# A change to a kernel

A Trainium2 kernel in raw Bass. Each change is traced through the code before it is run; then its result is given, and at the end why.

## The inputs

From the reference program:

~~~python
kernel_name = 'mk_xattn_ffn_d1_seqx_r4_3e3110'
~~~

The reference program's inputs, by name, type and shape:

~~~text
x: float32 [1, 2048, 256]
ctx_1024: float32 [1, 1601, 256]
L0_xattn_Wq: float32 [256, 256]
L0_xattn_bq: float32 [256]
L0_xattn_Wk: float32 [256, 256]
L0_xattn_bk: float32 [256]
L0_xattn_Wv: float32 [256, 256]
L0_xattn_bv: float32 [256]
L0_xattn_Wo: float32 [256, 256]
L0_xattn_bo: float32 [256]
L0_ffn_W_in: float32 [256, 1024]
L0_ffn_b_in: float32 [1024]
L0_ffn_W_out: float32 [1024, 256]
L0_ffn_b_out: float32 [256]
~~~

## The kernel

This version passes the check below. Parts that the changes do not touch are left out, as marked.

~~~python
import concourse.bass as bass
from concourse import mybir
from contextlib import ExitStack
import numpy as np
T = 2048
TC = 1601
D = 256
FF = 1024
NA, NB = 128, 16
NS, NG, NJ = 64, 16, 4
NM = 32
TOPK = int(2 * np.log(T))
AF = TC // NB
def shape_tables():
# ... lines 15 to 20 left out
    U = np.zeros((NS, NM, NB, 2))
    V = np.zeros((NS, NM, NB, 2))
# ... lines 23 to 44 left out
    UR, UI, W = np.zeros_like(U), np.zeros_like(U), np.zeros_like(V)
# ... lines 46 to 53 left out
    out = {
# ... lines 55 to 58 left out
        "FR": np.concatenate([F.reshape(NA, NG, NJ, 2).transpose(2, 1, 3, 0).reshape(NS, 256), np.zeros((64, 256))], 0),
        "J": np.repeat(np.eye(NJ), NM, axis=0),
        "JT": np.concatenate([np.repeat(np.eye(NJ), NM, axis=0).T, np.zeros((124, 128))], 0),
# ... lines 62 to 67 stand in the diff
    for k, x in out.items():
        at[k] = (pos, pos + x.shape[1])
        pos += x.shape[1]
    return np.concatenate(list(out.values()), 1).astype(np.float32), at, ind.reshape(1, -1).astype(np.float32)
def build(nc, x, ctx_in, wq, wk, wvT, wo, winT, wout, cols, rows, tab, indrow, out, at):
    f32, bf16, f16 = mybir.dt.float32, mybir.dt.bfloat16, mybir.dt.float16
    ALU, ACT, AX = mybir.AluOpType, mybir.ActivationFunctionType, mybir.AxisListType
    MAGIC = 12582912.0
    TAKEN, PAST = -3.3e38, -3.0e38
    NCONST = tab.shape[1]
    es = ExitStack()
    with es:
        SL = 4096
        arena = es.enter_context(nc.sbuf_tensor("arena", [128, 9 * SL], f32))
        def slot(n, cols=SL, skip=0):
            return arena[:, n * SL + skip:n * SL + skip + cols]
        xs = slot(0)
        cx = slot(1)
        xh = slot(2)
        xt = slot(3)
        BU = slot(4, 2048).rearrange("p (g c) -> p g c", g=NG)
        NM_ = slot(4, 2048, 2048).rearrange("p (g c) -> p g c", g=NG)
        indb = slot(4, 2048, 2048)
        ct = slot(5)
        kt = slot(6)
        qt = slot(7)
        wraw = slot(8)
        H = arena[:, 1 * SL:5 * SL].rearrange("p (f t) -> p f t", f=8)
        Hhi = arena[:, 6 * SL:8 * SL].bitcast(f16).rearrange("p (f t) -> p f t", f=8)
        Hlo5 = slot(5).bitcast(f16).rearrange("p (f t) -> p f t", f=4)
        Hlo8 = slot(8).bitcast(f16).rearrange("p (f t) -> p f t", f=4)
        yhi = slot(5, 2048).bitcast(bf16).rearrange("p (h t) -> p h t", h=2)
        ylo = slot(5, 2048, 2048).bitcast(bf16).rearrange("p (h t) -> p h t", h=2)
        def sb(name, shape, dt=f32):
            return es.enter_context(nc.sbuf_tensor(name, shape, dt))
        tabs = sb("tabs", [128, NCONST])
        def tb(name, p=128):
            return tabs[0:p, at[name][0]:at[name][1]]
        def tb3(name):
            return tb(name).rearrange("p (g c) -> p g c", g=NG)
# ... lines 108 to 110 left out
        bvb = sb("bvb", [128, 2, 128])
        winq = sb("winq", [128, 2, FF], bf16)
        woutq = sb("woutq", [128, 8, D], f16)
# ... lines 114 to 140 stand in the diff
        ss1, ss2 = small(8), small(8)
        ym, hm, am, yb, hb = small(4), small(16), small(1), small(1), small(1)
        ysc, hsc, sc1, sc2 = small(1), small(1), small(8), small(1)
        a1, a2, a3 = small(1, 1), small(1, 1), small(1, 1)
        ones = sb("ones", [128, 128])
        identb = sb("identb", [128, 128], bf16)
        ps = es.enter_context(nc.psum_tensor("ps", [128, 8, 512], f32))
        def sem(name):
            return es.enter_context(nc.semaphore(name))
# ... lines 150 to 178 stand in the diff
            "KP": lambda i: [(S["kt_ready"], i + 1)],
            "XD": lambda i: [(S["xt_a" if i % 2 == 0 else "xt_d"], i // 2 + 1)],
# ... lines 181 to 187 left out
            "ME": lambda i: [(S["mean_ready"], 1)],
            "VF": lambda i: [(S["vv_ready"], i + 1)],
# ... lines 190 to 207 stand in the diff
        def filled(eng, stage, i):
            eng.wait_ge(S["pe"], nth[stage, i] + 1)
        def take_bank(pe, stage, i):
            n = nth[stage, i]
            if n >= 8:
                prev, k = order[n - 8]
                for s, v in emptied[prev](k):
                    pe.wait_ge(s, v)
            return ps[:, n % 8, :]
        block = es.enter_context(nc.Block())
        @block.sync
        def _(sp):
# ... lines 220 to 227 left out
            x3 = x[0].rearrange("(a b) d -> a (b d)", b=NB)
            for i in range(4):
                sp.dma_start(xs[:, 1024 * i:1024 * i + 1024], x3[:, 1024 * i:1024 * i + 1024]).then_inc(ld_xs[i], 16)
            sp.dma_start(indb, indrow[0:1, :].to_broadcast([128, 2048])).then_inc(S["ld_ind"], 16)
            sp.dma_start(wq_s[:], wq.rearrange("(h p) n -> p h n", p=128)).then_inc(S["ld_wq"], 16)
            sp.dma_start(wvT_s[:], wvT.rearrange("(h p) n -> p h n", p=128)).then_inc(S["ld_wv"], 16)
            sp.dma_start(wo_s[:], wo.rearrange("(h p) n -> p h n", p=128)).then_inc(S["ld_wv"], 16)
            sp.dma_start(tabs[:, at["UT"][0]:NCONST], tab[:, at["UT"][0]:NCONST]).then_inc(S["ld_tab"], 16)
            sp.dma_start(rowv[:], rows[0:1, :].to_broadcast([128, 2 * D])).then_inc(S["ld_row"], 16)
            sp.dma_start(wraw[:, 0:2048].rearrange("p (f d) -> p f d", f=8),
                         winT.rearrange("(f p) d -> p f d", p=128)).then_inc(S["ld_win"], 16)
            sp.dma_start(wraw[:, 2048:4096].rearrange("p (f d) -> p f d", f=8),
# ... lines 240 to 260 stand in the diff
        def _(pool):
# ... lines 262 to 268 stand in the diff
            pool.wait_ge(S["ld_tab"], 16)
            g.tensor_copy(identb[:], tb("I")).then_inc(S["identb_ready"], 1)
            pool.wait_ge(S["identb_ready"], 1)
            for j in range(NJ):
                q = slice(32 * j, 32 * j + 32)
                g.tensor_copy(BU[q, :, q], tb3("UT")[q]).then_inc(S["bu_ready"], 1)
# ... lines 275 to 277 left out
            x3 = xs.rearrange("p (b d) -> p b d", b=NB)
            g.tensor_tensor(x3, x3, rowv[:, 0:D].unsqueeze(1).to_broadcast([128, NB, D]), ALU.add).then_inc(S["xb_ready"], 1)
            pool.wait_ge(S["xb_ready"], 1)
# ... lines 281 to 290 stand in the diff
            return v[:, 4 * bq:4 * bq + 4]
        @block.scalar
        def _(act):
            a = nc.scalar
            linked = [0]
            def link(ins_):
                linked[0] += 1
                ins_.then_inc(S["act_link"], 1)
                act.wait_ge(S["act_link"], linked[0])
# ... lines 300 to 311 left out
            for i in range(8):
# ... lines 313 to 320 left out
                else:
                    a.copy(dst, src).then_inc(S["qt_ready"], 1)
            for i in range(4):
                filled(act, "GR", i)
                for j in (0, 1):
                    q = slice(32 * j, 32 * j + 32)
                    ins_ = a.copy(gram[q, 4 * i:4 * i + 4, :],
                                  bank("GR", i).rearrange("p (g c) -> p g c", g=4)[q, :, q])
                ins_.then_inc(S["gram_a"], 1)
            filled(act, "WVO", 0)
            a.copy(wvo[:].rearrange("p h n -> p (h n)"), bank("WVO", 0)).then_inc(S["wvo_ready"], 1)
            filled(act, "BVO", 0)
# ... lines 333 to 366 stand in the diff
                c, f = n // 8, n % 8
# ... lines 368 to 378 stand in the diff
            linked = [0]
            def link(ins_):
                linked[0] += 1
                ins_.then_inc(S["dve_link"], 1)
                dve.wait_ge(S["dve_link"], linked[0])
            x3 = xs.rearrange("p (b d) -> p b d", b=NB)
# ... lines 385 to 400 left out
            def newton(lo, hi):
                r, n_, w = rs[:, lo:hi], nt[:, lo:hi], mv[:, lo:hi, 1]
                link(v.tensor_tensor(n_, r, r, ALU.mult))
                link(v.scalar_tensor_tensor(out=n_, in0=w, scalar=1e-5, in1=n_, op0=ALU.add, op1=ALU.mult))
                link(v.tensor_scalar(n_, n_, -0.5, 1.5, ALU.mult, ALU.add))
                link(v.tensor_tensor(r, r, n_, ALU.mult))
# ... lines 407 to 451 left out
            link(v.tensor_tensor(pr1, bank("UU", 0).rearrange("p (g c) -> p g c", g=NG), tb3("U"), ALU.mult))
# ... lines 453 to 455 left out
            def vproj(i):
                filled(dve, "VP", i)
                for k in range(2):
                    gg = 2 * i + k
                    ins_ = v.scalar_tensor_tensor(out=xh[:, 256 * gg:256 * gg + 256], in0=bvo[:],
                                                  scalar=tb("IND")[:, gg:gg + 1],
                                                  in1=bank("VP", i)[:, 256 * k:256 * k + 256],
# ... lines 463 to 499 stand in the diff
            link(v.tensor_tensor(pr2, tb3("W"), r2.unsqueeze(2).to_broadcast([128, NG, 32]), ALU.mult))
            dve.wait_ge(S["nz_ready"], 1)
            for j in range(NJ):
                q = slice(32 * j, 32 * j + 32)
# ... lines 504 to 539 stand in the diff
            link(v.reduce_max(a2, bank("AM1", 0)[0:1, 0:128], AX.X))
            v.tensor_scalar(a2, a2, 1e-8, None, ALU.max).then_inc(S["a1_ready"], 1)
# ... lines 542 to 546 left out
            v.tensor_scalar(sc1, wx, yb, None, ALU.mult).then_inc(S["ysc_ready"], 1)
            dve.wait_ge(S["yt_ready"], 8)
            yt3 = qt.rearrange("p (h t) -> p h t", h=2)
            def y_round(c):
                v.tensor_scalar(scr[:, c, :].rearrange("p (h t) -> p h t", h=2), yt3[:, :, 512 * c:512 * c + 512],
                                ysc, MAGIC, ALU.mult, ALU.add).then_inc(S["yu_ready"], 1)
            y_round(0)
            for c in range(4):
# ... lines 555 to 564 stand in the diff
                ins_ = v.tensor_reduce(hm[:, n:n + 1], H[:, f:f + 2, 512 * c:512 * c + 512], AX.XY, ALU.max,
                                       apply_absolute_value=True)
            link(ins_)
            v.reduce_max(am, hm, AX.X).then_inc(S["hm_ready"], 1)
# ... lines 569 to 572 left out
            link(v.tensor_copy(hb, bank("HM2", 0)[:, 0:1]))
            link(v.reciprocal(hsc, hb))
# ... lines 575 to 610 stand in the diff
            F = tb("F")
            def done(ins_):
                ins_.then_inc(S["pe"], 1)
# ... lines 614 to 636 left out
            for i in range(8):
# ... lines 638 to 641 left out
                for k in range(4):
                    b = 4 * bq + k
                    last = t.matmul(o[:, 128 * k:128 * k + 128], xh[:, 256 * b + 128 * h:256 * b + 128 * h + 128],
# ... lines 645 to 647 left out
            pe.wait_ge(S["xt_a"], 4)
            pe.wait_ge(S["xt_d"], 4)
            for i in range(8):
                h, c = i // 4, i % 4
                o = take_bank(pe, "QP", i)
# ... lines 653 to 669 stand in the diff
            for h in range(2):
                for k in range(2):
                    last = t.matmul(o[:, 256 * h:256 * h + 256], wvT_s[:, k, 128 * h:128 * h + 128], wo_s[:, k, :],
                                    start=(k == 0), stop=(k == 1))
            done(last)
            pe.wait_ge(S["bvb_ready"], 1)
            o = take_bank(pe, "BVO", 0)
# ... lines 677 to 682 stand in the diff
            o = take_bank(pe, "UU", 0)
            for g in range(NG):
                last = t.matmul(o[:, 32 * g:32 * g + 32], BU[:, g, :], gram[:, g, :], start=True, stop=True)
            done(last)
            def vproj(i):
                o = take_bank(pe, "VP", i)
                for m in range(2):
                    for k in range(2):
                        c0 = 2048 * k + 128 * (2 * i + m)
                        last = t.matmul(o[:, 256 * m:256 * m + 256], ct[:, c0:c0 + 128], wvo[:, k, :],
                                        start=(k == 0), stop=(k == 1))
                done(last)
            pe.wait_ge(S["wvo_ready"], 1)
            vproj(0)
            vproj(1)
# ... lines 698 to 714 stand in the diff
                    g = 2 * i + m
# ... lines 716 to 721 stand in the diff
            pe.wait_ge(S["wg_ready"], 1)
            o = take_bank(pe, "WG2", 0)
            done(t.matmul(o[:, 0:1], ones[0:1, :], a1, start=True, stop=True))
            for h in range(2):
                o = take_bank(pe, "WB", h).bitcast(bf16)
# ... lines 727 to 748 stand in the diff
                    g = 2 * i + m
# ... lines 750 to 762 stand in the diff
                        b = 2 * i + m
                        last = t.transpose(o[:, 256 * h + 128 * m:256 * h + 128 * m + 128],
                                           kt[:, 256 * b + 128 * h:256 * b + 128 * h + 128], tb("I"))
                done(last)
            pe.wait_ge(S["am_ready"], 1)
            o = take_bank(pe, "AM1", 0)
            done(t.transpose(o[0:1, 0:128], am, tb("I")))
            pe.wait_ge(S["a1_ready"], 1)
            o = take_bank(pe, "AM2", 0)
            done(t.matmul(o[:, 0:1], ones[0:1, :], a2, start=True, stop=True))
            pe.wait_ge(S["winq_ready"], 2)
            for n in range(32):
                c, f = n // 8, n % 8
                if f == 0:
                    pe.wait_ge(S["yq_ready"], c + 1)
                o = take_bank(pe, "M1", n)
                first = True
                for k in range(2):
                    for part in (yhi, ylo):
                        last = t.matmul(o, winq[:, k, 128 * f:128 * f + 128], part[:, k, 512 * c:512 * c + 512],
# ... lines 783 to 786 left out
            o = take_bank(pe, "HM1", 0)
            done(t.transpose(o[0:1, 0:128], am, tb("I")))
# ... lines 789 to 805 stand in the diff
    from concourse.bass_utils import run_bass_kernel_spmd
    def cols(v):
# ... lines 808 to 824 left out
~~~

## The check

Each version is built for the chip and then run in the instruction-level simulator with its race detector on. The run must end, and the outputs must be finite and agree with the reference within bounds. A version can fail by a data race, a semaphore race, a deadlock, NaN or inf, wrong values, a read of memory that it has not written, or a refusal by the build. The simulator fills memory that was never written with NaN and refuses most reads of bytes that still belong to an earlier tile. The race detector takes semaphore waits and drains, with what follows from them, as order. Queue order serves between TensorE's matmuls and transposes, except in the row-tile case below; on another engine it does not order a compute instruction's write after an earlier compute instruction's read, whatever the distance. It also counts as data races, when nothing orders them, two engines on one PSUM bank and 32-partition quadrant, reads included; two matmuls from different row tiles of one tiling mode into one bank and quadrant; and two Pool instructions in which different Q7 cores both read or both write the same 16 partitions, the cores being counted from each operand's start partition. A wait on an engine's compute instruction covers its earlier compute instructions. Most reads of SBUF or PSUM bytes last written under another tensor's name are refused, padding included.

## Change 1, to the kernel above

~~~diff
--- before.py
+++ after.py
@@ -62,6 +62,8 @@
         "UR": by_row(UR), "UI": by_row(UI), "V": by_row(V), "W": by_row(W),
         "FT": F.transpose(1, 2, 0).reshape(128, NA),
         "I": np.eye(128),
+        "L": np.triu(np.ones((128, 128)), 1),
+        "DK": np.concatenate([np.kron(np.eye(NB), np.ones((1, NB))), np.zeros((112, 256))], 0),
         "FS": F.reshape(NA, NG, NJ, 2).transpose(0, 3, 2, 1).reshape(NA, 128),
     }
     at, pos = {}, 0
@@ -114,27 +116,33 @@
         colv = sb("colv", [128, 14])
         rowv = sb("rowv", [128, 2 * D])
         scr = sb("scr", [128, 4, 1024])
-        winq_t = scr[:, 2, :].bitcast(bf16).rearrange("p (f d) -> p f d", f=8)
+        scr16 = scr[:].rearrange("p n c -> p (n c)").bitcast(mybir.dt.int16)\
+                      .rearrange("p (n c two) -> p n c two", n=4, two=2)[:, :, :, 0]
+        winq_t = wraw[:, 0:1024].bitcast(bf16).rearrange("p (f d) -> p f d", f=8)
         wtmp = scr[:, 3, 0:D]
         gram = scr[:, 0, 0:512].rearrange("p (g c) -> p g c", g=NG)
         pr1 = scr[:, 0, 512:1024].rearrange("p (g c) -> p g c", g=NG)
         pr2 = scr[:, 1, 0:512].rearrange("p (g c) -> p g c", g=NG)
         in4 = scr[0:NJ, 1, 512:1024]
-        rowA, rowB = slot(6, T + 8)[0:1], slot(7, T + 8)[0:1]
         ins = sb("ins", [NS, NM])
-        sm = sb("sm", [128, 512])
+        sm = sb("sm", [128, 640])
         sq = [0]
         def small(n, p=128):
             sq[0] += n
             return sm[0:p, sq[0] - n:sq[0]]
-        eps, one, negM = small(1), small(1), small(1)
+        eps, one, posM = small(1), small(1), small(1)
         bq128 = small(2)
         st = small(96).rearrange("p (b k) -> p b k", b=NB)
         mv = small(32).rearrange("p (b k) -> p b k", b=NB)
-        sd, rs, nt = small(16), small(16), small(16)
-        ab, mean, sel, ex, wu, wn = (small(16) for _ in range(6))
-        negmx, zr, rz = small(1), small(1), small(1)
-        m8a, m8b = small(8), small(8)
+        sd, rs, nt, nmr = small(16), small(16), small(16), small(16)
+        warm = small(2)
+        ab, mean, ex, wn, eq, pre, gone = (small(16) for _ in range(7))
+        negmx, zr, rz, eqrow, neq = (small(1) for _ in range(5))
+        m16 = small(16, NB)
+        v16, exv, eqv = small(16), small(16), small(16)
+        cand = scr[0:NB, 2, 0:256]
+        left = scr[0:NB, 2, 256:256 + 128]
+        left2 = scr[:, 2, 512:512 + 256]
         r1, r2 = small(16), small(16)
         wx, wm, wom = small(8), small(8), small(8)
         rf, wg, rwg = small(8), small(1), small(1)
@@ -150,29 +158,27 @@
         names = ("ld_F ld_wk ld_ind ld_wq ld_x ld_tab ld_wv ld_win ld_wout ld_col ld_row "
                  "pe dve_link act_link pool_const bu_ready xb_ready x2b_ready nz_ready "
                  "xh_ready kt_ready qt_ready wvo_ready bvo_ready bvb_ready gram_a gram_d ab_ready p2_ready in4_ready "
-                 "ins_in mean_ready row_in row_ready sel_in mx_ready ex_ready zr_ready wn_ready "
-                 "w1_ready w4_in vh_ready vv_ready w2_ready nm_d nm_p os_a os_d x2_ready sd_ready "
-                 "var_ready y_ready yt_ready am_ready a1_ready ysc_ready wintq_ready winq_ready "
+                 "ins_in mean_ready cand_ready v16_ready ex_ready zr_ready eq_ready wn_ready "
+                 "w1_ready w4_in vh_ready vv_ready w2_ready nm_ready os_a os_d x2_ready sd_ready "
+                 "var_ready st_ready rs_ready y_a y_d yt_ready am_ready a1_ready ysc_ready wintq_ready winq_ready "
                  "wom_ready wg_ready rf_ready yu_ready yhi_ready yq_ready h_ready hm_ready ha_ready hsc_ready "
-                 "hu_ready hp_ready hhi_ready hq_ready o_ready out_done ct_a ct_d xt_a xt_d bq_ready past_ready identb_ready").split()
+                 "hu_ready hp_ready hhi_ready hq_ready o_ready out_done ct_a ct_d xt_a xt_d bq_ready identb_ready").split()
         S = {n: sem(n) for n in names}
         ld_ctx = [sem(f"ld_ctx{i}") for i in range(5)]
         ld_xs = [sem(f"ld_x{i}") for i in range(4)]
         spec_in = [sem(f"spec_in{i}") for i in range(8)]
-        out_sem = [sem(f"out{i}") for i in range(8)]
+        spec_sw = [sem(f"spec_sw{i}") for i in range(4)]
         order = []
         order += [("CD", i) for i in range(8)] + [("KP", i) for i in range(8)]
         order += [("XD", i) for i in range(8)] + [("QP", i) for i in range(8)]
-        order += [("GR", i) for i in range(4)] + [("WVO", 0), ("BVO", 0), ("UU", 0)]
-        order += [("VP", i) for i in range(0, 2)] + [("IN", 0)]
-        order += [("VP", i) for i in range(2, 6)] + [("ME", 0)]
-        order += [("VP", i) for i in range(6, 8)] + [("VF", i) for i in range(8)]
-        order += [("WG1", 0), ("WG2", 0), ("WB", 0), ("WB", 1)]
-        order += [("MX", 0), ("ZZ", 0), ("W1", 0), ("W2", 0)]
+        order += [("WVO", 0), ("BVO", 0)] + [("GR", i) for i in range(4)] + [("UU", 0)]
+        order += [("VP", 0), ("VP", 1), ("IN", 0), ("VP", 2), ("VP", 3), ("ME", 0), ("TM", 0), ("VP", 4), ("BC", 0)]
+        order += [("VP", 5), ("EQ", 0), ("VP", 6), ("W1", 0), ("VP", 7), ("VF", 0), ("VF", 1), ("W2", 0)]
+        order += [("VF", i) for i in range(2, 8)] + [("WG1", 0), ("WG2", 0), ("WB", 0), ("WB", 1)]
         order += [("OO", i) for i in range(8)] + [("IV", i) for i in range(8)]
         order += [("TY", i) for i in range(8)] + [("AM1", 0), ("AM2", 0)]
         order += [("M1", i) for i in range(32)] + [("HM1", 0), ("HM2", 0)]
-        order += [("M2", i) for i in range(8)]
+        order += [("M2", i) for i in range(16)]
         nth = {u: n for n, u in enumerate(order)}
         emptied = {
             "CD": lambda i: [(S["ct_a" if i % 2 == 0 else "ct_d"], i // 2 + 1)],
@@ -190,18 +196,20 @@
             "WG1": lambda i: [(S["wg_ready"], 1)],
             "WG2": lambda i: [(S["rf_ready"], 1)],
             "WB": lambda i: [(S["winq_ready"], i + 1)],
-            "MX": lambda i: [(S["ex_ready"], 1)],
-            "ZZ": lambda i: [(S["wn_ready"], 1)],
+            "TM": lambda i: [(S["cand_ready"], 1)],
+            "BC": lambda i: [(S["v16_ready"], 1)],
+            "EQ": lambda i: [(S["wn_ready"], 1)],
             "W1": lambda i: [(S["w1_ready"], 1)],
             "W2": lambda i: [(S["w2_ready"], 1)],
             "OO": lambda i: [(S["os_a" if i % 2 == 0 else "os_d"], i // 2 + 1)],
-            "IV": lambda i: [(S["x2_ready"], i + 1)],
+            "IV": lambda i: [(S["x2_ready"], i + 1), (S["st_ready"], i + 1)],
             "TY": lambda i: [(S["yt_ready"], i + 1)],
             "AM1": lambda i: [(S["a1_ready"], 1)],
             "AM2": lambda i: [(S["ysc_ready"], 1)],
             "M1": lambda i: [(S["h_ready"], i + 1)],
             "HM1": lambda i: [(S["ha_ready"], 1)],
             "HM2": lambda i: [(S["hsc_ready"], 1)],
+            "M2": lambda i: [(S["o_ready"], i + 1)],
         }
         def bank(stage, i):
             return ps[:, nth[stage, i] % 8, :]
@@ -240,21 +248,17 @@
                          wout.rearrange("(f p) d -> p f d", p=128)).then_inc(S["ld_wout"], 16)
             sp.wait_ge(S["in4_ready"], 1)
             sp.dma_start(ins[:], in4.rearrange("j (g c) -> j g c", g=NG)).then_inc(S["ins_in"], 16)
-            sp.wait_ge(S["mean_ready"], 1)
-            sp.dma_start(rowA[:, 0:T].rearrange("o (a b) -> o a b", b=NB), mean).then_inc(S["row_in"], 16)
-            sp.wait_ge(S["row_ready"], 1)
-            sp.dma_start(sel, rowA[:, 0:T].rearrange("o (a b) -> o a b", b=NB)).then_inc(S["sel_in"], 16)
             sp.wait_ge(S["w1_ready"], 1)
             sp.dma_start(in4.rearrange("j (g c) -> j g c", g=NG), ins[:]).then_inc(S["w4_in"], 16)
             os3 = cx.rearrange("p (g c) -> p g c", g=NG)
             or3 = ct.rearrange("p (b c) -> p b c", b=NB)
             for i in range(8):
                 sp.wait_ge(S["os_a" if i % 2 == 0 else "os_d"], i // 2 + 1)
-                for g in (2 * i, 2 * i + 1):
+                for g in (2 * i, 2 * i + 1) if i % 2 else (2 * i,):
                     sp.dma_start(or3[8 * g:8 * g + 8], os3[:, g, :]).then_inc(spec_in[i], 16)
             o3 = out[0].rearrange("(a b) d -> a (b d)", b=NB)
             for i in range(8):
-                sp.wait_ge(S["o_ready"], i + 1)
+                sp.wait_ge(S["o_ready"], 2 * i + 2)
                 sp.dma_start(o3[:, 512 * i:512 * i + 512], xs[:, 512 * i:512 * i + 512]).then_inc(S["out_done"], 16)
             sp.wait_ge(S["out_done"], 8 * 16)
         @block.gpsimd
@@ -262,7 +266,7 @@
             g = nc.gpsimd
             g.memset(ones[:], 1.0)
             g.memset(one, 1.0)
-            g.memset(negM, -MAGIC)
+            g.memset(posM, MAGIC)
             g.memset(eps, 1e-5)
             g.memset(BU, 0.0).then_inc(S["pool_const"], 1)
             pool.wait_ge(S["pool_const"], 1)
@@ -281,10 +285,13 @@
             pool.wait_ge(S["kt_ready"], 8)
             g.memset(NM_, 0.0).then_inc(S["nz_ready"], 1)
             pool.wait_ge(S["nz_ready"], 1)
-            pool.wait_ge(S["gram_a"], 4)
-            g.memset(rowA[:, T:T + 8], PAST).then_inc(S["past_ready"], 1)
-            pool.wait_ge(S["past_ready"], 1)
-            pool.wait_ge(S["y_ready"], 4)
+            for i in range(0, 8, 2):
+                pool.wait_ge(S["os_a"], i // 2 + 1)
+                gg = 2 * i + 1
+                g.dma_start(ct[8 * gg:8 * gg + 8, :].rearrange("p (b c) -> p b c", b=NB),
+                            cx.rearrange("p (g c) -> p g c", g=NG)[:, gg, :]).then_inc(spec_sw[i // 2], 16)
+            pool.wait_ge(S["y_a"], 4)
+            pool.wait_ge(S["y_d"], 4)
             g.tensor_tensor(x3, x3, rowv[:, D:2 * D].unsqueeze(1).to_broadcast([128, NB, D]), ALU.add).then_inc(S["x2b_ready"], 1)
         def spread(buf, h, bq):
             v = buf[:, h * 2048:(h + 1) * 2048].rearrange("p (s b r) -> p b s r", b=NB, r=2)
@@ -333,34 +340,54 @@
             a.copy(bvo[:], bank("BVO", 0)[:, 0:D]).then_inc(S["bvo_ready"], 1)
             filled(act, "IN", 0)
             a.copy(in4, bank("IN", 0)[0:NJ, :]).then_inc(S["in4_ready"], 1)
+            a.activation(warm[:, 0:1], one, ACT.Exp)
+            act.wait_ge(S["v16_ready"], 1)
+            link(a.mul(negmx, v16[:, 0:1], -1.0))
+            a.activation(exv[:, 0:TOPK], v16[:, 0:TOPK], ACT.Exp, bias=negmx, accum_out=zr)
+            a.activation(ex, mean, ACT.Exp, bias=negmx).then_inc(S["ex_ready"], 1)
+            filled(act, "W1", 0)
+            act.wait_ge(S["ins_in"], 16)
+            a.copy(ins[:].rearrange("s (b r) -> s r b", r=2), bank("W1", 0)[0:NS, 0:32].rearrange("s (r b) -> s r b", r=2))\
+             .then_inc(S["w1_ready"], 1)
             for i in range(8):
                 filled(act, "VF", i)
                 a.copy(xt[:, 512 * i:512 * i + 512], bank("VF", i)).then_inc(S["vv_ready"], 1)
             for i in range(2):
                 filled(act, "WB", i)
                 a.copy(winq[:, i, :], bank("WB", i).bitcast(bf16)).then_inc(S["winq_ready"], 1)
-            filled(act, "MX", 0)
-            link(a.mul(negmx, bank("MX", 0)[:, 0:1], -1.0))
-            a.activation(ex, mean, ACT.Exp, bias=negmx).then_inc(S["ex_ready"], 1)
-            filled(act, "W1", 0)
-            act.wait_ge(S["ins_in"], 16)
-            a.copy(ins[:].rearrange("s (b r) -> s r b", r=2), bank("W1", 0)[0:NS, 0:32].rearrange("s (r b) -> s r b", r=2))\
-             .then_inc(S["w1_ready"], 1)
             for i in range(0, 8, 2):
                 filled(act, "OO", i)
                 a.copy(cx[:, 512 * i:512 * i + 512], bank("OO", i)).then_inc(S["os_a"], 1)
-            act.wait_ge(S["var_ready"], 2)
-            a.activation(sd[:, 0:8], mv[:, 0:8, 1], ACT.Sqrt, bias=eps).then_inc(S["sd_ready"], 1)
-            act.wait_ge(S["var_ready"], 3)
-            a.activation(sd[:, 8:16], mv[:, 8:16, 1], ACT.Sqrt, bias=eps).then_inc(S["sd_ready"], 1)
-            for i in range(8):
-                filled(act, "TY", i)
-                a.copy(qt.rearrange("p (h t) -> p h t", h=2)[:, :, 256 * i:256 * i + 256],
-                       bank("TY", i).rearrange("p (h t) -> p h t", h=2)).then_inc(S["yt_ready"], 1)
+            x3 = xs.rearrange("p (b d) -> p b d", b=NB)
+            y3 = kt.rearrange("p (b d) -> p b d", b=NB)
+            def transposed(k):
+                for i in (2 * k, 2 * k + 1):
+                    filled(act, "TY", i)
+                    a.copy(qt.rearrange("p (h t) -> p h t", h=2)[:, :, 256 * i:256 * i + 256],
+                           bank("TY", i).rearrange("p (h t) -> p h t", h=2)).then_inc(S["yt_ready"], 1)
+            def normalise(k):
+                act.wait_ge(S["rs_ready"], k + 1)
+                for b in (4 * k, 4 * k + 1):
+                    ins_ = a.activation(y3[:, b, :], x3[:, b, :], ACT.Identity, bias=nmr[:, b:b + 1], scale=rs[:, b:b + 1])
+                ins_.then_inc(S["y_a"], 1)
+            for k in range(4):
+                for i in (2 * k, 2 * k + 1):
+                    filled(act, "IV", i)
+                    a.copy(xs[:, 512 * i:512 * i + 512], bank("IV", i)).then_inc(S["x2_ready"], 1)
+                act.wait_ge(S["x2_ready"], 2 * k + 2)
+                act.wait_ge(S["var_ready"], k + 2)
+                a.activation(sd[:, 4 * k:4 * k + 4], mv[:, 4 * k:4 * k + 4, 1], ACT.Sqrt, bias=eps).then_inc(S["sd_ready"], 1)
+                if k >= 1:
+                    normalise(k - 1)
+                if k >= 2:
+                    transposed(k - 2)
+            normalise(3)
+            transposed(2)
+            transposed(3)
+            a.activation(warm[:, 1:2], one, ACT.Gelu)
             for c in range(4):
                 act.wait_ge(S["yu_ready"], c + 1)
-                a.activation(yhi[:, :, 512 * c:512 * c + 512],
-                             scr[:, c, :].rearrange("p (h t) -> p h t", h=2), ACT.Identity, bias=negM)\
+                a.copy(yhi[:, :, 512 * c:512 * c + 512], scr16[:, c, :].rearrange("p (h t) -> p h t", h=2))\
                  .then_inc(S["yhi_ready"], 1)
             act.wait_ge(S["ysc_ready"], 1)
             for n in range(32):
@@ -368,11 +395,25 @@
                 filled(act, "M1", n)
                 a.activation(H[:, f, 512 * c:512 * c + 512], bank("M1", n), ACT.Gelu,
                              bias=colv[:, 6 + f:7 + f], scale=sc1[:, f:f + 1]).then_inc(S["h_ready"], 1)
+            act.wait_ge(S["hsc_ready"], 1)
+            def rounded(n):
+                c, f = n // 4, 2 * (n % 4)
+                if n >= 4:
+                    act.wait_ge(S["hq_ready"], n - 3)
+                a.activation(scr[:, n % 4, :].rearrange("p (f t) -> p f t", f=2), H[:, f:f + 2, 512 * c:512 * c + 512],
+                             ACT.Identity, bias=posM, scale=hsc).then_inc(S["hu_ready"], 1)
+            def high(n):
+                c, f = n // 4, 2 * (n % 4)
+                act.wait_ge(S["hu_ready"], n + 1)
+                for k in range(2):
+                    ins_ = a.mul(Hhi[:, f + k, 512 * c:512 * c + 512], scr16[:, n % 4, 512 * k:512 * k + 512],
+                                 rf[:, f + k:f + k + 1])
+                ins_.then_inc(S["hhi_ready"], 1)
+            rounded(0)
             for n in range(16):
-                c, f = n // 4, 2 * (n % 4)
-                act.wait_ge(S["hp_ready"], n + 1)
-                a.copy(Hhi[:, f:f + 2, 512 * c:512 * c + 512],
-                       scr[:, n % 4, :].rearrange("p (f t) -> p f t", f=2)).then_inc(S["hhi_ready"], 1)
+                if n < 15:
+                    rounded(n + 1)
+                high(n)
         @block.vector
         def _(dve):
             v = nc.vector
@@ -463,37 +504,45 @@
                                                   op0=ALU.mult, op1=ALU.add)
                 ins_.then_inc(S["vh_ready"], 1)
             dve.wait_ge(S["bvo_ready"], 1)
-            for i in range(6):
+            for i in range(4):
                 vproj(i)
             filled(dve, "ME", 0)
             v.tensor_copy(mean, bank("ME", 0)[:, 0:NB]).then_inc(S["mean_ready"], 1)
-            for i in range(6, 8):
-                vproj(i)
-            dve.wait_ge(S["row_in"], 16)
-            link(v.max(m8a[0:1, :], rowA[:, 0:T]))
-            dve.wait_ge(S["past_ready"], 1)
-            link(v.match_replace(rowB[:, :], m8a[0:1, :], rowA[:, :], TAKEN))
-            link(v.max(m8b[0:1, :], rowB[:, 0:T]))
-            link(v.memset(m8b[0:1, TOPK - 8:8], PAST))
-            v.match_replace(rowA[:, :], m8b[0:1, :], rowB[:, :], TAKEN).then_inc(S["row_ready"], 1)
-            filled(dve, "WG1", 0)
-            v.reduce_max(a1, bank("WG1", 0)[0:1, 0:128], AX.X).then_inc(S["wg_ready"], 1)
-            filled(dve, "WG2", 0)
-            link(v.tensor_copy(wg, bank("WG2", 0)[:, 0:1]))
-            link(v.reciprocal(rwg, wg))
-            v.tensor_scalar(rf, wom, rwg, None, ALU.mult).then_inc(S["rf_ready"], 1)
-            dve.wait_ge(S["sel_in"], 16)
+            filled(dve, "TM", 0)
+            tm = bank("TM", 0)[0:NB, 0:128]
+            link(v.max(m16[:, 0:8], tm))
+            link(v.match_replace(left, m16[:, 0:8], tm, TAKEN))
+            link(v.max(m16[:, 8:16], left))
+            v.tensor_tensor(cand.rearrange("p (k i) -> p k i", k=NB), m16.unsqueeze(1).to_broadcast([NB, NB, NB]),
+                            tb("DK", NB).rearrange("p (k i) -> p k i", k=NB), ALU.mult).then_inc(S["cand_ready"], 1)
+            vproj(4)
+            filled(dve, "BC", 0)
+            bc = bank("BC", 0)[:, 0:256]
+            link(v.max(v16[:, 0:8], bc))
+            link(v.match_replace(left2, v16[:, 0:8], bc, TAKEN))
+            v.max(v16[:, 8:16], left2).then_inc(S["v16_ready"], 1)
+            dve.wait_ge(S["v16_ready"], 1)
+            last_v = v16[:, TOPK - 1:TOPK]
+            link(v.tensor_scalar(eq, mean, last_v, None, ALU.is_equal))
+            v.reduce_sum(eqrow, eq, AX.X).then_inc(S["eq_ready"], 1)
+            link(v.tensor_scalar(eqv[:, 0:TOPK], v16[:, 0:TOPK], last_v, None, ALU.is_equal))
+            link(v.reduce_sum(neq, eqv[:, 0:TOPK], AX.X))
+            vproj(5)
             dve.wait_ge(S["ex_ready"], 1)
-            link(v.tensor_scalar(sel, sel, 0.5 * (TAKEN + PAST), None, ALU.is_le))
-            link(v.tensor_tensor(wu, sel, ex, ALU.mult))
-            v.reduce_sum(zr, wu, AX.X).then_inc(S["zr_ready"], 1)
-            filled(dve, "ZZ", 0)
-            link(v.reciprocal(rz, bank("ZZ", 0)[:, 0:1]))
-            v.tensor_scalar(wn, wu, rz, None, ALU.mult).then_inc(S["wn_ready"], 1)
+            link(v.reciprocal(rz, zr))
+            filled(dve, "EQ", 0)
+            link(v.tensor_tensor_scan(pre, ones[:, 0:NB], eq, bank("EQ", 0)[:, 0:1], ALU.mult, ALU.add))
+            link(v.scalar_tensor_tensor(out=gone, in0=pre, scalar=neq, in1=eq, op0=ALU.is_le, op1=ALU.mult))
+            link(v.scalar_tensor_tensor(out=gone, in0=mean, scalar=last_v, in1=gone, op0=ALU.is_gt, op1=ALU.add))
+            v.scalar_tensor_tensor(out=wn, in0=gone, scalar=rz, in1=ex, op0=ALU.mult, op1=ALU.mult)\
+             .then_inc(S["wn_ready"], 1)
+            vproj(6)
+            vproj(7)
             filled(dve, "W2", 0)
             w2 = bank("W2", 0).rearrange("p (g c) -> p g c", g=NG)
             v.tensor_tensor(pr1, w2, tb3("UR"), ALU.mult)
-            link(v.tensor_tensor(pr2, w2, tb3("UI"), ALU.mult))
+            v.tensor_tensor(pr2, w2, tb3("UI"), ALU.mult).then_inc(S["w2_ready"], 1)
+            dve.wait_ge(S["w2_ready"], 1)
             v.tensor_reduce(r1, pr1, AX.X, ALU.add)
             link(v.tensor_reduce(r2, pr2, AX.X, ALU.add))
             v.tensor_tensor(pr1, tb3("V"), r1.unsqueeze(2).to_broadcast([128, NG, 32]), ALU.mult)
@@ -504,36 +553,52 @@
                 dst = NM_[q, :, q].rearrange("p g (r b) -> p g b r", r=2)
                 ins_ = v.tensor_tensor(dst, pr1[q].rearrange("p g (b r) -> p g b r", r=2),
                                        pr2[q].rearrange("p g (b r) -> p g b r", r=2), ALU.add)
-            ins_.then_inc(S["w2_ready"], 1)
+            ins_.then_inc(S["nm_ready"], 1)
+            filled(dve, "WG1", 0)
+            v.reduce_max(a1, bank("WG1", 0)[0:1, 0:128], AX.X).then_inc(S["wg_ready"], 1)
+            filled(dve, "WG2", 0)
+            link(v.tensor_copy(wg, bank("WG2", 0)[:, 0:1]))
+            link(v.reciprocal(rwg, wg))
+            v.tensor_scalar(rf, wom, rwg, None, ALU.mult).then_inc(S["rf_ready"], 1)
             for i in range(1, 8, 2):
                 filled(dve, "OO", i)
                 v.tensor_copy(cx[:, 512 * i:512 * i + 512], bank("OO", i)).then_inc(S["os_d"], 1)
             y3 = kt.rearrange("p (b d) -> p b d", b=NB)
-            dve.wait_ge(S["xb_ready"], 1)
-            for half in range(2):
-                for i in range(4 * half, 4 * half + 4):
+            def statistics(k):
+                for i in (2 * k, 2 * k + 1):
                     filled(dve, "IV", i)
-                    v.tensor_tensor(xs[:, 512 * i:512 * i + 512], bank("IV", i), xs[:, 512 * i:512 * i + 512], ALU.add)\
-                     .then_inc(S["x2_ready"], 1)
-                    dve.wait_ge(S["x2_ready"], i + 1)
-                    for b in (2 * i, 2 * i + 1):
-                        ins_ = v.bn_stats(st[:, b, :], x3[:, b, :])
-                link(ins_)
-                for b in range(8 * half, 8 * half + 8):
+                    for m in range(2):
+                        ins_ = v.bn_stats(st[:, 2 * i + m, :], bank("IV", i)[:, 256 * m:256 * m + 256])
+                    ins_.then_inc(S["st_ready"], 1)
+                dve.wait_ge(S["st_ready"], 2 * k + 2)
+                for b in range(4 * k, 4 * k + 4):
                     ins_ = v.bn_aggr(mv[:, b, :], st[:, b, :])
                 ins_.then_inc(S["var_ready"], 1)
-            for half in range(2):
-                dve.wait_ge(S["sd_ready"], 2 + half)
-                link(v.reciprocal(rs[:, 8 * half:8 * half + 8], sd[:, 8 * half:8 * half + 8]))
-                newton(8 * half, 8 * half + 8)
-                for b in range(8 * half, 8 * half + 8):
+            def normalise(k):
+                q = slice(4 * k, 4 * k + 4)
+                dve.wait_ge(S["sd_ready"], 2 + k)
+                link(v.reciprocal(rs[:, q], sd[:, q]))
+                newton(4 * k, 4 * k + 4)
+                v.scalar_tensor_tensor(out=nmr[:, q], in0=mv[:, q, 0], scalar=-1.0, in1=rs[:, q],
+                                       op0=ALU.mult, op1=ALU.mult).then_inc(S["rs_ready"], 1)
+                dve.wait_ge(S["x2_ready"], 2 * k + 2)
+                for b in (4 * k + 2, 4 * k + 3):
                     ins_ = v.tensor_scalar(y3[:, b, :], x3[:, b, :], mv[:, b, 0:1], rs[:, b:b + 1], ALU.subtract, ALU.mult)
-                    if b % 4 == 3:
-                        k = b // 4
-                        ins_.then_inc(S["y_ready"], 1)
-                        dve.wait_ge(S["y_ready"], k + 1)
-                        ins_ = v.tensor_reduce(ym[:, k:k + 1], y3[:, 4 * k:4 * k + 4, :].rearrange("p b d -> p (b d)"), AX.X, ALU.max,
-                                               apply_absolute_value=True)
+                ins_.then_inc(S["y_d"], 1)
+            def largest(k):
+                dve.wait_ge(S["y_a"], k + 1)
+                dve.wait_ge(S["y_d"], k + 1)
+                return v.tensor_reduce(ym[:, k:k + 1], y3[:, 4 * k:4 * k + 4, :].rearrange("p b d -> p (b d)"), AX.X,
+                                       ALU.max, apply_absolute_value=True)
+            for k in range(4):
+                statistics(k)
+                if k >= 1:
+                    normalise(k - 1)
+                if k >= 2:
+                    largest(k - 2)
+            normalise(3)
+            largest(2)
+            ins_ = largest(3)
             link(ins_)
             v.reduce_max(am, ym, AX.X).then_inc(S["am_ready"], 1)
             filled(dve, "AM1", 0)
@@ -555,10 +620,8 @@
                 if c < 3:
                     y_round(c + 1)
                 dve.wait_ge(S["yhi_ready"], c + 1)
-                v.scalar_tensor_tensor(out=ylo[:, :, 512 * c:512 * c + 512],
-                                       in0=scr[:, c, :].rearrange("p (h t) -> p h t", h=2), scalar=MAGIC,
-                                       in1=yhi[:, :, 512 * c:512 * c + 512],
-                                       op0=ALU.subtract, op1=ALU.subtract).then_inc(S["yq_ready"], 1)
+                v.tensor_tensor(ylo[:, :, 512 * c:512 * c + 512], scr16[:, c, :].rearrange("p (h t) -> p h t", h=2),
+                                yhi[:, :, 512 * c:512 * c + 512], ALU.subtract).then_inc(S["yq_ready"], 1)
             for n in range(16):
                 c, f = n // 4, 2 * (n % 4)
                 dve.wait_ge(S["h_ready"], 2 * n + 2)
@@ -575,36 +638,28 @@
             link(v.tensor_scalar(hsc, hsc, 32767.0, None, ALU.mult))
             link(v.tensor_scalar(sc2, hb, 1.0 / 32767.0, 1.0 / 127.0, ALU.mult, ALU.mult))
             v.tensor_scalar(sc2, sc2, wg, None, ALU.mult).then_inc(S["hsc_ready"], 1)
-            def lo_of(n):
+            def low(n):
                 c, f = n // 4, 2 * (n % 4)
                 dve.wait_ge(S["hhi_ready"], n + 1)
                 part = (Hlo5 if f < 4 else Hlo8)[:, f % 4:f % 4 + 2, 512 * c:512 * c + 512]
-                v.tensor_tensor(part, scr[:, n % 4, :].rearrange("p (f t) -> p f t", f=2),
-                                Hhi[:, f:f + 2, 512 * c:512 * c + 512], ALU.subtract).then_inc(S["hq_ready"], 1)
-            def final(i):
-                filled(dve, "M2", i)
-                v.scalar_tensor_tensor(out=xs[:, 512 * i:512 * i + 512], in0=bank("M2", i), scalar=sc2,
-                                       in1=xs[:, 512 * i:512 * i + 512], op0=ALU.mult, op1=ALU.add)\
+                for k in range(2):
+                    ins_ = v.scalar_tensor_tensor(out=part[:, k, :], in0=scr16[:, n % 4, 512 * k:512 * k + 512],
+                                                  scalar=rf[:, f + k:f + k + 1], in1=Hhi[:, f + k, 512 * c:512 * c + 512],
+                                                  op0=ALU.mult, op1=ALU.subtract)
+                ins_.then_inc(S["hq_ready"], 1)
+            def final(b):
+                filled(dve, "M2", b)
+                v.scalar_tensor_tensor(out=xs[:, 256 * b:256 * b + 256], in0=bank("M2", b)[:, 0:256], scalar=sc2,
+                                       in1=xs[:, 256 * b:256 * b + 256], op0=ALU.mult, op1=ALU.add)\
                  .then_inc(S["o_ready"], 1)
             dve.wait_ge(S["x2b_ready"], 1)
             for n in range(16):
-                c, f = n // 4, 2 * (n % 4)
-                if n >= 4:
-                    dve.wait_ge(S["hq_ready"], n - 3)
-                u = scr[:, n % 4, :]
-                link(v.tensor_scalar(u.rearrange("p (f t) -> p f t", f=2), H[:, f:f + 2, 512 * c:512 * c + 512],
-                                     hsc, MAGIC, ALU.mult, ALU.add))
-                v.tensor_scalar(u[:, 0:512], u[:, 0:512], MAGIC, rf[:, f:f + 1], ALU.subtract, ALU.mult)
-                v.tensor_scalar(u[:, 512:1024], u[:, 512:1024], MAGIC, rf[:, f + 1:f + 2], ALU.subtract, ALU.mult)\
-                 .then_inc(S["hp_ready"], 1)
-                if n >= 1:
-                    lo_of(n - 1)
-                if n % 4 == 3 and n > 4:
-                    final(2 * (n // 4) - 2)
-                    final(2 * (n // 4) - 1)
-            lo_of(15)
-            final(6)
-            final(7)
+                low(n)
+                if n >= 8 and n % 4 == 3:
+                    for b in range(n - 11, n - 7):
+                        final(b)
+            for b in range(8, 16):
+                final(b)
         @block.tensor
         def _(pe):
             t = nc.tensor
@@ -653,17 +708,6 @@
                 for k in range(2):
                     last = t.matmul(o, wq_s[:, k, 128 * h:128 * h + 128], xt[:, 2048 * k + 512 * c:2048 * k + 512 * c + 512],
                                     start=(k == 0), stop=(k == 1))
-                done(last)
-            pe.wait_ge(S["kt_ready"], 8)
-            pe.wait_ge(S["qt_ready"], 8)
-            for i in range(4):
-                o = take_bank(pe, "GR", i)
-                for m in range(4):
-                    g = 4 * i + m
-                    for k in range(2):
-                        c0 = 2048 * k + 128 * g
-                        last = t.matmul(o[:, 128 * m:128 * m + 128], kt[:, c0:c0 + 128], qt[:, c0:c0 + 128],
-                                        start=(k == 0), stop=(k == 1))
                 done(last)
             pe.wait_ge(S["ld_wv"], 32)
             o = take_bank(pe, "WVO", 0)
@@ -677,6 +721,17 @@
             for k in range(2):
                 last = t.matmul(o[:, 0:D], bvb[:, k, :], wo_s[:, k, :], start=(k == 0), stop=(k == 1))
             done(last)
+            pe.wait_ge(S["kt_ready"], 8)
+            pe.wait_ge(S["qt_ready"], 8)
+            for i in range(4):
+                o = take_bank(pe, "GR", i)
+                for m in range(4):
+                    g = 4 * i + m
+                    for k in range(2):
+                        c0 = 2048 * k + 128 * g
+                        last = t.matmul(o[:, 128 * m:128 * m + 128], kt[:, c0:c0 + 128], qt[:, c0:c0 + 128],
+                                        start=(k == 0), stop=(k == 1))
+                done(last)
             pe.wait_ge(S["bu_ready"], NJ)
             pe.wait_ge(S["gram_a"], 4)
             pe.wait_ge(S["gram_d"], 4)
@@ -698,17 +753,33 @@
             pe.wait_ge(S["ab_ready"], 1)
             o = take_bank(pe, "IN", 0)
             done(t.matmul(o[0:NJ, :], tb("J"), pr2.rearrange("p g c -> p (g c)"), start=True, stop=True))
-            for i in range(2, 6):
-                vproj(i)
+            vproj(2)
+            vproj(3)
             pe.wait_ge(S["ins_in"], 16)
             o = take_bank(pe, "ME", 0)
             for r in range(2):
                 last = t.matmul(o[:, 0:NB], tb("FR", NS)[:, 128 * r:128 * r + 128], ins[:, r:NM:2],
                                 start=(r == 0), stop=(r == 1))
             done(last)
-            for i in range(6, 8):
-                vproj(i)
-            for i in range(8):
+            pe.wait_ge(S["mean_ready"], 1)
+            o = take_bank(pe, "TM", 0)
+            done(t.transpose(o[0:NB, 0:128], mean, tb("I")))
+            vproj(4)
+            pe.wait_ge(S["cand_ready"], 1)
+            o = take_bank(pe, "BC", 0)
+            done(t.matmul(o[:, 0:256], ones[0:NB, :], cand, start=True, stop=True))
+            vproj(5)
+            pe.wait_ge(S["eq_ready"], 1)
+            o = take_bank(pe, "EQ", 0)
+            done(t.matmul(o[:, 0:1], tb("L"), eqrow, start=True, stop=True))
+            vproj(6)
+            pe.wait_ge(S["wn_ready"], 1)
+            o = take_bank(pe, "W1", 0)
+            for r in range(2):
+                last = t.matmul(o[0:NS, 16 * r:16 * r + 16], tb("FS")[:, NS * r:NS * r + NS], wn, start=True, stop=True)
+            done(last)
+            vproj(7)
+            def vspec(i):
                 pe.wait_ge(S["vh_ready"], i + 1)
                 o = take_bank(pe, "VF", i)
                 for m in range(2):
@@ -716,6 +787,13 @@
                     last = t.matmul(o[:, 256 * m:256 * m + 256], BU[:, g, :], xh[:, 256 * g:256 * g + 256],
                                     start=True, stop=True)
                 done(last)
+            vspec(0)
+            vspec(1)
+            pe.wait_ge(S["w4_in"], 16)
+            o = take_bank(pe, "W2", 0)
+            done(t.matmul(o, tb("JT", NJ), in4, start=True, stop=True))
+            for i in range(2, 8):
+                vspec(i)
             pe.wait_ge(S["wom_ready"], 1)
             o = take_bank(pe, "WG1", 0)
             done(t.transpose(o[0:1, 0:128], wg, tb("I")))
@@ -727,22 +805,8 @@
                 for f in range(8):
                     last = t.transpose(o[:, 128 * f:128 * f + 128], winq_t[:, f, 128 * h:128 * h + 128], identb[:])
                 done(last)
-            pe.wait_ge(S["row_ready"], 1)
-            o = take_bank(pe, "MX", 0)
-            done(t.matmul(o[:, 0:1], ones[0:1, :], m8a[0:1, 0:1], start=True, stop=True))
-            pe.wait_ge(S["zr_ready"], 1)
-            o = take_bank(pe, "ZZ", 0)
-            done(t.matmul(o[:, 0:1], ones[:], zr, start=True, stop=True))
-            pe.wait_ge(S["wn_ready"], 1)
-            o = take_bank(pe, "W1", 0)
-            for r in range(2):
-                last = t.matmul(o[0:NS, 16 * r:16 * r + 16], tb("FS")[:, NS * r:NS * r + NS], wn, start=True, stop=True)
-            done(last)
-            pe.wait_ge(S["w4_in"], 16)
-            o = take_bank(pe, "W2", 0)
-            done(t.matmul(o, tb("JT", NJ), in4, start=True, stop=True))
             pe.wait_ge(S["vv_ready"], 8)
-            pe.wait_ge(S["w2_ready"], 1)
+            pe.wait_ge(S["nm_ready"], 1)
             for i in range(8):
                 o = take_bank(pe, "OO", i)
                 for m in range(2):
@@ -750,13 +814,19 @@
                     last = t.matmul(o[:, 256 * m:256 * m + 256], NM_[:, g, :], xt[:, 256 * g:256 * g + 256],
                                     start=True, stop=True)
                 done(last)
-            for i in range(8):
-                pe.wait_ge(spec_in[i], 32)
+            pe.wait_ge(S["xb_ready"], 1)
             for i in range(8):
                 o = take_bank(pe, "IV", i)
-                done(t.matmul(o, tb("FT"), ct[:, 512 * i:512 * i + 512], start=True, stop=True))
-            for i in range(8):
-                pe.wait_ge(S["y_ready"], i // 2 + 1)
+                t.matmul(o, tb("I"), xs[:, 512 * i:512 * i + 512], start=True, stop=False)
+            for i in range(8):
+                pe.wait_ge(spec_in[i], 32 if i % 2 else 16)
+            for i in range(4):
+                pe.wait_ge(spec_sw[i], 16)
+            for i in range(8):
+                done(t.matmul(bank("IV", i), tb("FT"), ct[:, 512 * i:512 * i + 512], start=False, stop=True))
+            for i in range(8):
+                pe.wait_ge(S["y_a"], i // 2 + 1)
+                pe.wait_ge(S["y_d"], i // 2 + 1)
                 o = take_bank(pe, "TY", i)
                 for h in range(2):
                     for m in range(2):
@@ -789,17 +859,17 @@
             pe.wait_ge(S["ha_ready"], 1)
             o = take_bank(pe, "HM2", 0)
             done(t.matmul(o[:, 0:1], ones[0:1, :], a3, start=True, stop=True))
-            for i in range(8):
-                pe.wait_ge(S["hq_ready"], 4 * (i // 2) + 4)
-                o = take_bank(pe, "M2", i)
-                for m in range(2):
-                    b = 2 * i + m
-                    for f in range(8):
-                        for part in range(2):
-                            w = Hhi[:, f] if part == 0 else (Hlo5 if f < 4 else Hlo8)[:, f % 4]
-                            last = t.matmul(o[:, 256 * m:256 * m + 256], w[:, 128 * b:128 * b + 128], woutq[:, f, :],
-                                            start=(f == 0 and part == 0), stop=(f == 7 and part == 1))
-                done(last)
+            for c in range(4):
+                o = [take_bank(pe, "M2", 4 * c + k) for k in range(4)]
+                for f in range(8):
+                    pe.wait_ge(S["hq_ready"], 4 * c + f // 2 + 1)
+                    for k in range(4):
+                        t0 = 128 * (4 * c + k)
+                        low = (Hlo5 if f < 4 else Hlo8)[:, f % 4]
+                        t.matmul(o[k][:, 0:256], Hhi[:, f, t0:t0 + 128], woutq[:, f, :], start=(f == 0), stop=False)
+                        last = t.matmul(o[k][:, 0:256], low[:, t0:t0 + 128], woutq[:, f, :], start=False, stop=(f == 7))
+                        if f == 7:
+                            done(last)
 def kernel(x, ctx_1024, L0_xattn_Wq, L0_xattn_bq, L0_xattn_Wk, L0_xattn_bk, L0_xattn_Wv, L0_xattn_bv,
            L0_xattn_Wo, L0_xattn_bo, L0_ffn_W_in, L0_ffn_b_in, L0_ffn_W_out, L0_ffn_b_out):
     import concourse.bacc as bacc
~~~

### Trace

1. Hunks in order.
 - Tables gain "L" [128,128] and "DK" [128,256].
 - `scr16` is an int16 low-half view of scr. `winq_t` moves to wraw[:, 0:1024]. rowA and rowB go; sm grows to 640; cand, left and left2 sit in scr slot 2.
 - Semaphores: cand, v16, eq, nm, st, rs, y_a, y_d and spec_sw come in; row_in, row_ready, sel_in, past_ready, y_ready and others go.
 - `order` and `emptied` are rearranged: TM, BC, EQ are new, M2 has 16 units, and IV is emptied by two semaphores.
 - sync drops the row DMAs; Pool takes four of the spectrum DMAs and waits on y_a and y_d.
 - ACT: new exp path, IV copies into xs, half of the normalising, `rounded` and `high`.
 - DVE: top-k on TM and BC, `statistics` from PSUM, `normalise`, `largest`, `low`, `final` by 256 columns.
 - PE: GR moves after BVO, the VP units interleave, IV accumulates x by identity, M2 runs four banks per group.

2. Does sm hold all the small columns? Running sum: 3, 5, 101, 133, 197 (sd, rs, nt, nmr), 199 (warm), 311, 316, 332 (m16), 380, 412, 436, 446, then 16 for ss1 and ss2 gives 462, 485, 496, 499. That leaves 141 columns to spare. It fits.

3. Do PE's program order and `order` agree? Numbers: WVO 32, BVO 33, GR 34-37, UU 38, VP0 39, VP1 40, IN 41, VP2 42, VP3 43, ME 44, TM 45, VP4 46, BC 47, VP5 48, EQ 49, VP6 50, W1 51, VP7 52, VF0 53, VF1 54, W2 55, VF2-7 56-61, WG1 62, WG2 63, WB 64-65, OO 66-73, IV 74-81, TY 82-89, AM 90-91, M1 92-123, HM 124-125, M2 126-141. The printed PE blocks run in this order, and every unit makes one `done`, so `filled` counts are right. In M2 the four `done` calls come in k order at f = 7.

4. Is there a cycle in the top-k chain? DVE: VP0-3, ME, TM, VP4, BC, eq_ready, VP5, EQ, wn_ready, VP6, VP7, W2. PE waits mean_ready before TM, cand_ready before BC, eq_ready before EQ and wn_ready before W1; DVE raises each after units that PE has already issued. Bank reuse: BC 47 needs VP0 emptied, EQ 49 needs IN, VP7 52 needs ME, VF0 53 needs TM, W2 55 needs BC. All are met earlier. ACT copies W1 before VF0, and VF7 (61) needs only vv_ready 1. The chain runs through. PE now waits on bvb_ready before GR; the line that raises it is left out, so that dependence cannot be read here.

5. Are the top-k values well formed? TM gives mean transposed, [16,128]. `m16` takes 16 maxima per row; cand[p,k,i] = m16[p,i]·DK, which is nonzero only for k = p, so the ones[0:16] matmul yields 256 real candidates on every partition. TOPK = int(15.249) = 15, within v16. left and left2 are written in full before they are read, each behind `link`. The tie logic counts prefix ties against `neq`, with "L" strictly upper so that earlier partitions are summed. It is sound.

6. Is the int16 view right? u + 1.5·2^23 leaves the integer in two's complement in the low 16 bits, and |u| ≤ 32767 holds for H by `hsc`. The little half is index 0 of `two`. `low` reads scr16 behind hhi_ready n+1, and `rounded(n)` waits hq_ready n-3 before it reuses the slot: at n = 4, hq_ready 1. Closed by that wait.

7. winq_t now lies over the winT source it is made from. Block f is written at wraw columns 128f to 128f+128 and its source is 256f to 256f+256, so an in-order loop through wtmp does not overwrite unread blocks. The loop itself is left out, so its waits cannot be checked.

8. Spectrum DMAs: on even i sync sends g = 2i and Pool sends 2i+1; on odd i sync sends both. PE waits spec_in at 16 or 32 and spec_sw at 16, each the full sum. All 16 rows of ct are covered.

9. IV accumulation: bank 74+i mod 8 is 2,3,4,5,6,7,0,1. `t.matmul(o, tb("I"), xs[...], start=True, stop=False)` opens one group per bank, then `start=False` adds FT·ct. Only one group is open per bank, so the clear in the first matmul harms no other. xs is read behind xb_ready.

10. Who reads the IV banks? ACT: `filled(act, "IV", i)` then `a.copy(xs[:, 512 * i:512 * i + 512], bank("IV", i)).then_inc(S["x2_ready"], 1)`. DVE: `filled(dve, "IV", i)` then two `v.bn_stats(st[...], bank("IV", i)[...])`, with `st_ready`. Both wait only for pe at 75+i, and both read all 128 partitions. Does anything order one after the other?

11. Try i = 0, bank 2. Before it ACT has done the even OO copies, and DVE the odd OO copies; neither waits on the other's IV read. DVE `statistics` holds no x2_ready wait; its x2_ready wait comes in `normalise(k)`, after `statistics(k+1)`, or after `statistics(3)` for k = 3. ACT's copy holds no st_ready wait; its var_ready wait follows the two copies. At i = 2 (bank 4), ACT has passed var_ready 2, which orders only statistics(0) before it; DVE's reads of bank 4 stay unordered against ACT's copy. At i = 7 (bank 1), var_ready 4 covers statistics(2), not the reads of IV7. No line closes it.

12. Does `emptied["IV"]` help? It lists x2_ready i+1 and st_ready i+1, but PE waits on them at TY, so it orders the next PE write and not the two readers. The GR banks differ: ACT takes q = 0 and 32 there, a quadrant split; IV has no split. The Trainium skill's PSUM page states that ScalarE-read with VectorE-read on one bank and quadrant is a collision, and that colliding readers mostly get wrong data.

13. Remaining places. ACT and DVE in the k loop: var_ready k+2, sd_ready k+2 and rs_ready k+1 are raised in a consistent order, given the first rise from the earlier normalisation, whose lines are left out. Pool's xs update waits y_a 4 and y_d 4, so both normalising readers are past. `final` waits x2b_ready. M2 140 reuses M2 132's bank behind o_ready 7, which `final` raises by n = 11 and 15. No cycle appears.

14. Weighing: the unordered ACT and DVE reads of one PSUM bank are present for all eight IV units, in every quadrant and on every schedule. The left-out writers of bvb and winq_t could only add a lesser doubt, and no build refusal shows in the printed operands. The forecast is a data race reported on the first IV bank, between `a.copy(xs..., bank("IV", i))` and `bn_stats` on the same bank.

Verdict before the run: it fails with a data race (chance of passing: 4 in 100).

### Result

The version failed with a data race.

~~~text
PsumBankConflict: PSUM bank conflict (core 0): Activation READ(ps) and the earlier DVE READ(ps) both use PSUM bank 2, partitions 0-31, and nothing orders them: the earlier instruction is DVE instruction #175 and engine Activation is only synchronized with DVE instructions through #173.
Prior Instruction I-751 : DVE BNStats out=[dt.float32@sm_set+11:[[640, 128], [1, 6]]] in=[dt.float32@ps_set+1280:[[4096, 128], [1, 256]]]  update:S[st_ready]++1
Current Instruction I-250 : ACT TensorCopy wait:S[pe]>=75 out=[dt.float32@arena_set:[[36864, 128], [1, 512]]] in=[dt.float32@ps_set+1024:[[4096, 128], [1, 512]]]  update:S[x2_ready]++1
~~~

## Trying a fix

Step 11 found this: DVE's second `bn_stats` (#175, `ps_set+1280`, bank 2) and ACT's copy I-250 (`pe`>=75) both read IV 0, with ACT synchronized only through DVE #173. ACT must wait for `st_ready` i + 1; DVE raises it without needing that copy.

~~~diff
--- before.py
+++ after.py
@@ -374,4 +374,5 @@
                 for i in (2 * k, 2 * k + 1):
                     filled(act, "IV", i)
+                    act.wait_ge(S["st_ready"], i + 1)
                     a.copy(xs[:, 512 * i:512 * i + 512], bank("IV", i)).then_inc(S["x2_ready"], 1)
                 act.wait_ge(S["x2_ready"], 2 * k + 2)
~~~

Each ACT copy of an IV bank now follows both `bn_stats` of it, for all eight units. No cycle appears: before `statistics(k)` DVE needs ACT only up to `normalise(k - 3)` and the copies and square roots of group k - 2, all earlier in ACT's order. The later paths, int16 rounding, TY and M2, have not run past this point and may hide a fault, but their printed waits and counts close. Chance of passing: 80 in 100.

The patched version passed the check.

The pass confirms that the added `st_ready` wait cures the fault with no cycle, and that the later paths pass this check; the patched version was not run on a chip. It gives up the overlap of the two reads of one unit. The try's "ACT must wait for `st_ready` i + 1" is too strong: DVE could instead wait for `x2_ready` i + 1 before `bn_stats`, since ACT's copies come before its `var_ready` wait.

## Why change 1 failed

The rule is in the check and on the Trainium skill's PSUM page: two engines on one bank and quadrant collide, reads included. Before the change DVE alone read the IV banks, adding them into xs, and `bn_stats` read xs in SBUF. The page reports error 1004 and mostly wrong data for overlapping ScalarE and VectorE reads, so a chip would be harmed where they overlap (not run).

The trace in hindsight. Steps 10 to 12 decided it: they name both readers and the missing wait. Step 8's closing count is wrong: `or3[8 * g:8 * g + 8]` makes 16 groups of eight rows, all 128 rows of ct, not 16 rows. Steps 4, 7 and 13 rest partly on left-out lines (`bvb_ready`, the winq_t loop, the first `sd_ready`), and step 12's GR split shows only ACT's half. The patched version keeps the new top-k, the int16 view, the moved winq_t and the split spectrum DMAs, and passes, so under this check those doubts are settled.

To carry over. When a change has a second engine access a PSUM bank and 32-partition quadrant, even if both engines only read, look for an order between the two accesses: a shared wait on the producing matmul, or a wait by the next writer on both, does not order them.
